# Moving normalisation work from GPSIMD to VectorE, splitting the next batch's x preparation into stages, and re-ordering the attention/FFN pipeline

A Trainium2 kernel in raw Bass, reviewed for correctness before it was run.

## The reference

~~~python
import numpy as np
import jax
import jax.numpy as jnp
def _softmax(x, axis=-1):
    return jax.nn.softmax(x, axis=axis)
def _gelu(x):
    return jax.nn.gelu(x, approximate=True)
def _silu(x):
    return jax.nn.silu(x)
def _sigmoid(x):
    return jax.nn.sigmoid(x)
def _layernorm(x, axis=-1, eps=1e-05):
    m = jnp.mean(x, axis=axis, keepdims=True)
    v = jnp.var(x, axis=axis, keepdims=True)
    return (x - m) / jnp.sqrt(v + eps)
def _scatter_add(tgt, idx, src, axis=0):
    return tgt.at[idx].add(src)
def _segment_sum(src, seg, n):
    return jax.ops.segment_sum(src, seg, n)
kernel_name = 'mk_sandwich_d1_jaxref_r4_3d54b5'
def setup_inputs(seed: int=0):
    np.random.seed(seed)
    _w = jnp.asarray
    def _L0_attn_setup():
        import jax, jax.numpy as jnp
        import numpy as np
        D_M = 256
        D_K = 256
        D_V = 256
        key = jax.random.key(seed)
        k1, k2, k3 = jax.random.split(key, 3)
        t = jax.random.normal(k1, (4, 512, D_M), dtype=jnp.float32)
        W_qkv = jax.random.normal(k2, (2 * D_K + D_V, D_M), dtype=jnp.float32) * (1.0 / np.sqrt(D_M))
        b_qkv = jax.random.normal(k3, (2 * D_K + D_V,), dtype=jnp.float32) * 0.01
        return {'t': t, 'W_qkv': W_qkv, 'b_qkv': b_qkv}
    _L0_attn_in = _L0_attn_setup()
    def _L0_ffn_setup():
        import jax, jax.numpy as jnp
        import numpy as np
        DIM = 256
        HIDDEN = 768
        SCALE = 1.0 / 127.0
        def _dequant(w_int, dtype):
            return w_int.astype(dtype) * jnp.asarray(SCALE, dtype)
        key = jax.random.key(seed)
        k_x, k_g, k_u, k_d = jax.random.split(key, 4)
        x = jax.random.normal(k_x, (4, 512, DIM), dtype=jnp.float32)
        w_gate = jax.random.randint(k_g, (HIDDEN, DIM), -127, 128, dtype=jnp.int32)
        w_up = jax.random.randint(k_u, (HIDDEN, DIM), -127, 128, dtype=jnp.int32)
        w_down = jax.random.randint(k_d, (DIM, HIDDEN), -127, 128, dtype=jnp.int32)
        return {'x': x, 'w_gate': w_gate, 'w_up': w_up, 'w_down': w_down}
    _L0_ffn_in = _L0_ffn_setup()
    _d = {'L0_attn_t': _L0_attn_in['t'], 'L0_attn_W_qkv': _L0_attn_in['W_qkv'], 'L0_attn_b_qkv': _L0_attn_in['b_qkv'], 'L0_ffn_w_gate': _L0_ffn_in['w_gate'], 'L0_ffn_w_up': _L0_ffn_in['w_up'], 'L0_ffn_w_down': _L0_ffn_in['w_down']}
    _x0 = _d['L0_attn_t']
    _d['L0_attn_t'] = jax.random.normal(jax.random.fold_in(jax.random.key(seed), 1), (16, 1024, 256), dtype=_x0.dtype)
    del _x0
    return _d
def reference(L0_attn_t, L0_attn_W_qkv, L0_attn_b_qkv, L0_ffn_w_gate, L0_ffn_w_up, L0_ffn_w_down):
    def _L0_attn_ref(t, W_qkv, b_qkv):
        import jax, jax.numpy as jnp
        import numpy as np
        D_M = 256
        D_K = 256
        D_V = 256
        qkv = jnp.einsum('bnd,ed->bne', t, W_qkv) + b_qkv
        Q = qkv[:, :, :D_K]
        K = qkv[:, :, D_K:2 * D_K]
        V = qkv[:, :, 2 * D_K:]
        scores = jnp.einsum('bqd,bkd->bqk', Q, K) / jnp.sqrt(jnp.float32(D_K)).astype(Q.dtype)
        attn = jax.nn.softmax(scores, axis=-1)
        return jnp.einsum('bqk,bkv->bqv', attn, V)
    def _L0_ffn_ref(x, w_gate, w_up, w_down):
        import jax, jax.numpy as jnp
        import numpy as np
        DIM = 256
        HIDDEN = 768
        SCALE = 1.0 / 127.0
        def _dequant(w_int, dtype):
            return w_int.astype(dtype) * jnp.asarray(SCALE, dtype)
        wg = _dequant(w_gate, x.dtype)
        wu = _dequant(w_up, x.dtype)
        wd = _dequant(w_down, x.dtype)
        gate = jnp.einsum('bsd,hd->bsh', x, wg)
        up = jnp.einsum('bsd,hd->bsh', x, wu)
        h = jax.nn.silu(gate) * up
        return jnp.einsum('bsh,dh->bsd', h, wd)
    x = L0_attn_t
    x = x + _layernorm(_L0_attn_ref(_layernorm(x, axis=-1), L0_attn_W_qkv, L0_attn_b_qkv), axis=-1)
    x = x + _layernorm(_L0_ffn_ref(_layernorm(x, axis=-1), L0_ffn_w_gate, L0_ffn_w_up, L0_ffn_w_down), axis=-1)
    return x
_drawn_inputs = setup_inputs
def setup_inputs(seed=0):
    import zlib
    import numpy as np
    out = dict(_drawn_inputs(seed))
    spreads = {}
    factors = {}
    for name, (base, spread) in spreads.items():
        noise = np.random.default_rng([zlib.crc32(name.encode()), seed]).standard_normal(out[name].shape)
        drawn = base * np.exp(spread * noise) if base else spread * noise
        out[name] = jnp.asarray(drawn.astype(out[name].dtype))
    for name, factor in factors.items():
        out[name] = (out[name] * factor).astype(out[name].dtype)
    return out
~~~

## The kernel before

This version passed the check below.

~~~python
import concourse.bass as bass
from concourse import mybir
from contextlib import ExitStack
B, N, D, F = 16, 1024, 256, 768
NT = N // 128
NC = F // 128
EPS = 1e-5
SCALE = 1.0 / 127.0
class Queues:
    def __init__(self):
        self.ops = {e: [] for e in ("pe", "act", "dve", "pool", "sp")}
        self.count = {}
    def put(self, engine, fn, waits=(), sig=None, step=1):
        got = None
        if sig is not None:
            self.count[sig] = self.count.get(sig, 0) + step
            got = (sig, self.count[sig])
        self.ops[engine].append((fn, [w for w in waits if w is not None], sig, step))
        return got
    def play(self, engine, handle, sems, part, seen, *args):
        for fn, waits, sig, step in part:
            for name, value in waits:
                if seen.get(name, 0) < value:
                    handle.wait_ge(sems[name], value)
                    seen[name] = value
            inst = fn(handle, *args)
            if sig is not None:
                inst.then_inc(sems[sig], step)
def sandwich(nc, x_d, wqkv_d, b_d, wg_d, wu_d, wd_d, out_d):
    f32 = mybir.dt.float32
    f32r = mybir.dt.float32r
    i32 = mybir.dt.int32
    ALU = mybir.AluOpType
    ACT = mybir.ActivationFunctionType
    AX = mybir.AxisListType
    ctx = ExitStack()
    with ctx:
        def sb(name, shape, dt=f32):
            return ctx.enter_context(nc.sbuf_tensor(name, shape, dt))
        def pb(name, shape):
            return ctx.enter_context(nc.psum_tensor(name, shape, f32))
        X = [sb(f"X{i}", [128, NT, D]) for i in range(2)]
        xh, xl = sb("xh", [128, NT, D], f32r), sb("xl", [128, NT, D], f32r)
        xTh, xTl = sb("xTh", [128, 2, N], f32r), sb("xTl", [128, 2, N], f32r)
        zTh, zTl = sb("zTh", [128, 2, N], f32r), sb("zTl", [128, 2, N], f32r)
        P = sb("P", [128, 3, N])
        PTh, PTl = sb("PTh", [128, NT, 512], f32r), sb("PTl", [128, NT, 512], f32r)
        oTh, oTl = sb("oTh", [128, 2, 512], f32r), sb("oTl", [128, 2, 512], f32r)
        yTh, yTl = sb("yTh", [128, 2, 512], f32r), sb("yTl", [128, 2, 512], f32r)
        xn = sb("xn", [128, 4, D])
        yt = sb("yt", [128, 4, D])
        yn = sb("yn", [128, 4, D])
        hf = sb("hf", [128, 2, 512])
        ft = sb("ft", [128, 4, D])
        Ah, Al = sb("Ah", [128, 2, D], f32r), sb("Al", [128, 2, D], f32r)
        Vh, Vl = sb("Vh", [128, 2, D], f32r), sb("Vl", [128, 2, D], f32r)
        Gh, Gl = sb("Gh", [128, 2, F], f32r), sb("Gl", [128, 2, F], f32r)
        Uh, Ul = sb("Uh", [128, 2, F], f32r), sb("Ul", [128, 2, F], f32r)
        Wh, Wl = sb("Wh", [128, NC, D], f32r), sb("Wl", [128, NC, D], f32r)
        cb = sb("cb", [128, 2])
        bq = sb("bq", [128, 2])
        b1 = sb("b1", [1, 3 * D])
        bvb = sb("bvb", [128, D])
        one1 = sb("one1", [1, 128])
        ones = sb("ones", [128, 1])
        mhalf = sb("mhalf", [128, NT])
        ident = sb("ident", [128, 128])
        fl = sb("fl", [128, 8])
        flag = sb("flag", [1, 1], i32)
        st1, mv1, rs1 = sb("st1", [128, NT, 6]), sb("mv1", [128, NT, 2]), sb("rs1", [128, NT])
        st2, mv2, rs2 = sb("st2", [128, 4, 6]), sb("mv2", [128, 4, 2]), sb("rs2", [128, 4])
        st3, mv3, rs3 = sb("st3", [128, 4, 6]), sb("mv3", [128, 4, 2]), sb("rs3", [128, 4])
        st4, mv4, rs4 = sb("st4", [128, 4, 6]), sb("mv4", [128, 4, 2]), sb("rs4", [128, 4])
        nmx = sb("nmx", [128, 4])
        rsum = sb("rsum", [128, 8])
        rinv = sb("rinv", [128, 8])
        SB = [pb("S0", [128, 1024]), pb("S1", [128, 1024])]
        TB = [pb("T0", [128, 512]), pb("T1", [128, 512])]
        OB = [pb("O0", [128, 512]), pb("O1", [128, 512])]
        q = Queues()
        put = q.put
        sfree = [(), ()]
        tfree = [(), ()]
        ofree = [(), ()]
        tturn = [0]
        def tbank():
            i = tturn[0] % 2
            tturn[0] += 1
            return i
        def f(ap):
            return ap.bitcast(f32)
        def split(src, hi, lo, ready, after=(), bias=None):
            if bias is None:
                h = put("act", lambda e: e.activation(hi, src, ACT.Copy), [ready, *after], "a_hi")
                l = put("dve", lambda e: e.tensor_tensor(out=lo, in0=src, in1=f(hi), op=ALU.subtract),
                        [ready, h, *after], "v_lo")
            else:
                h = put("act", lambda e: e.activation(hi, src, ACT.Identity, bias=bias), [ready, *after], "a_hi")
                l = put("dve", lambda e: e.scalar_tensor_tensor(out=lo, in0=src, scalar=bias, in1=f(hi),
                                                               op0=ALU.add, op1=ALU.subtract),
                        [ready, h, *after], "v_lo")
            return h, l
        def mm3(pe, out, pairs):
            terms = []
            for sh, sl, mh, ml in pairs:
                terms += [(sh, mh), (sh, ml), (sl, mh)]
            for i, (s, m) in enumerate(terms):
                last = pe.matmul(out, s, m, start=(i == 0), stop=(i == len(terms) - 1))
            return last
        wq_s = X[1][:, 0:6, :]
        P2 = P[:, :, :].rearrange("p a b -> p (a b)")
        g_i = P2[:, 0:6 * D].bitcast(i32).rearrange("p (c d) -> p c d", d=D)
        u_i = P2[:, 6 * D:12 * D].bitcast(i32).rearrange("p (c d) -> p c d", d=D)
        g_f = P2[:, 0:6 * D].rearrange("p (c d) -> p c d", d=D)
        u_f = P2[:, 6 * D:12 * D].rearrange("p (c d) -> p c d", d=D)
        d_t = [yt[:, 0:3, :].rearrange("p a b -> p (a b)"), yn[:, 0:3, :].rearrange("p a b -> p (a b)")]
        l_w = put("sp", lambda e: e.dma_start(wq_s, wqkv_d.rearrange("(c p) d -> p c d", p=128)), (), "d_wqkv", 16)
        l_b = put("sp", lambda e: e.dma_start(b1[:, :], b_d.rearrange("(a n) -> a n", a=1)), (), "d_bias", 16)
        loads = {}
        def load_x(b, after=()):
            loads[b] = put("sp", lambda e: e.dma_start(X[b % 2][:, :, :], x_d[b, :, :].rearrange("(p t) d -> p t d", t=NT)),
                           after, f"d_x{b % 2}", 16)
        load_x(0)
        l_g = put("sp", lambda e: e.dma_start(g_i, wg_d.rearrange("(c p) d -> p c d", p=128)), (), "d_g", 16)
        l_u = put("sp", lambda e: e.dma_start(u_i, wu_d.rearrange("(c p) d -> p c d", p=128)), (), "d_u", 16)
        for i in range(2):
            l_d = put("sp", lambda e, i=i: e.dma_start(d_t[i].bitcast(i32), wd_d[i * 128:(i + 1) * 128, :]), (), "d_d", 16)
        c_id = put("pool", lambda e: e.memset(ident[:, :], 0.0), (), "p_const")
        c_id = put("pool", lambda e: e.affine_select(out=ident[:, :], in_=ident[:, :], compare_op=ALU.not_equal,
                                                     fill=1.0, base=0, pattern=[[-1, 128]], channel_multiplier=1),
                   [c_id], "p_const")
        c_on = put("pool", lambda e: e.memset(ones[:, :], 1.0), (), "p_const")
        c_on = put("pool", lambda e: e.memset(one1[:, :], 1.0), (), "p_const")
        c_on = put("pool", lambda e: e.memset(mhalf[:, :], -0.5), (), "p_const")
        for di in range(2):
            k = tbank()
            m = put("pe", lambda e, di=di, k=k, **_: [
                e.matmul(TB[k][:, 0:D], wq_s[:, c, di * 128:(di + 1) * 128], wq_s[:, 2 + c, :],
                         start=(c == 0), stop=(c == 1)) for c in range(2)][-1],
                    [l_w, *tfree[k]], "t_w")
            h = put("act", lambda e, di=di, k=k: e.activation(Ah[:, di, :], TB[k][:, 0:D], ACT.Copy, scale=1.0 / 16), [m], "a_hi")
            l = put("dve", lambda e, di=di, k=k: e.scalar_tensor_tensor(
                out=Al[:, di, :], in0=TB[k][:, 0:D], scalar=1.0 / 16, in1=f(Ah[:, di, :]),
                op0=ALU.mult, op1=ALU.subtract), [m, h], "v_lo")
            tfree[k] = (h, l)
        A_ok = (h, l)
        k = tbank()
        for c in range(2):
            m = put("pe", lambda e, c=c, k=k, **_: e.matmul(TB[k][:, c:c + 1], b1[0:1, c * 128:(c + 1) * 128], one1[0:1, 0:1],
                                                            start=True, stop=True), [l_b, c_on, *tfree[k]], "t_w")
        v0 = put("dve", lambda e, k=k: e.tensor_copy(bq[:, :], TB[k][:, 0:2]), [m], "v_w")
        tfree[k] = (v0,)
        k = tbank()
        for dj in range(2):
            m = put("pe", lambda e, dj=dj, k=k, **_: [
                e.matmul(TB[k][:, dj:dj + 1], wq_s[:, 2 + c, dj * 128:(dj + 1) * 128], bq[:, c:c + 1],
                         start=(c == 0), stop=(c == 1)) for c in range(2)][-1],
                    [l_w, v0, *tfree[k]], "t_w")
        m = put("pe", lambda e, k=k, **_: e.matmul(TB[k][:, 256:512], one1[0:1, :], b1[0:1, 2 * D:3 * D], start=True, stop=True),
                [c_on], "t_w")
        v1 = put("dve", lambda e, k=k: e.tensor_scalar(cb[:, :], TB[k][:, 0:2], scalar1=1.0 / 16, scalar2=None, op0=ALU.mult),
                 [m], "v_w")
        v2 = put("dve", lambda e, k=k: e.tensor_copy(bvb[:, :], TB[k][:, 256:512]), [m], "v_w")
        tfree[k] = (v2,)
        bias_ok = v2
        def transposed(blocks, out_h, out_l, ready, after=()):
            k = tbank()
            n = len(blocks)
            m = put("pe", lambda e, k=k, **_: [
                e.transpose(TB[k][:, j * 128:(j + 1) * 128], blk, ident[:, :]) for j, blk in enumerate(blocks)][-1],
                    [*ready, *tfree[k]], "t_tr")
            src = TB[k][:, 0:n * 128]
            if len(out_h.shape) == 3:
                src = src.rearrange("p (a b) -> p a b", a=out_h.shape[1])
            h, l = split(src, out_h, out_l, m, after)
            tfree[k] = (h, l)
            return m, (h, l)
        for di in range(2):
            _, V_ok = transposed([wq_s[:, 4 + c, di * 128:(di + 1) * 128] for c in range(2)],
                                 Vh[:, di, :], Vl[:, di, :], [l_w, c_id])
        w_end = V_ok
        def norm_stats(src, st, mv, waits):
            a = put("dve", lambda e: e.bn_stats(st, src), waits, "v_st")
            return put("dve", lambda e: e.bn_aggr(mv, st), [a], "v_mv")
        def inv_std(rs, mv, eps, waits, sig):
            a = put("pool", lambda e: e.tensor_scalar(rs, mv, scalar1=eps, scalar2=None, op0=ALU.add), waits, sig)
            return put("pool", lambda e: e.tensor_tensor(out=rs, in0=rs, in1=mhalf[:, 0:rs.shape[1]], op=ALU.pow),
                       [a, c_on], sig)
        last = {}
        def stats1(b):
            X_ = X[b % 2]
            for t in range(NT):
                m = norm_stats(X_[:, t, :], st1[:, t, :], mv1[:, t, :], [loads[b], last.get("xhat")])
            last["rs1"] = inv_std(rs1[:, :], mv1[:, :, 1], EPS, [m], "p_rs1")
        def xhat(b):
            X_ = X[b % 2]
            for t in range(NT):
                s = t % 4
                n = put("pool", lambda e, t=t, s=s: e.tensor_scalar(
                    xn[:, s, :], X_[:, t, :], scalar1=mv1[:, t, 0:1], scalar2=rs1[:, t:t + 1],
                    op0=ALU.subtract, op1=ALU.mult), [last["rs1"], last.get(f"xn{s}"), last.get(f"xnT{s}")], "p_xn")
                h = put("act", lambda e, t=t, s=s: e.activation(xh[:, t, :], xn[:, s, :], ACT.Copy),
                        [n, last.get("PV")], "a_xh")
                l = put("pool", lambda e, t=t, s=s: e.tensor_tensor(out=xl[:, t, :], in0=xn[:, s, :], in1=f(xh[:, t, :]),
                                                                   op=ALU.subtract), [n, h, last.get("PV")], "p_xl")
                last[f"xn{s}"] = l
                if t % 2 == 1:
                    for dd in range(1):
                        m, ok = transposed(
                            [xn[:, (t - 1) % 4, 0:128], xn[:, s, 0:128], xn[:, (t - 1) % 4, 128:256], xn[:, s, 128:256]],
                            xTh[:, :, (t - 1) * 128:(t + 1) * 128], xTl[:, :, (t - 1) * 128:(t + 1) * 128],
                            [n, c_id], [last.get("S")])
                        last[f"xnT{s}"] = last[f"xnT{(t - 1) % 4}"] = m
                        last["xT"] = ok
            last["xhat"] = l
        def zproj(b, g):
            for dj in range(2):
                k = tbank()
                m = put("pe", lambda e, k=k, dj=dj, **_: mm3(e, TB[k][:, :], [
                    (Ah[:, di, dj * 128:(dj + 1) * 128], Al[:, di, dj * 128:(dj + 1) * 128],
                     xTh[:, di, g * 512:(g + 1) * 512], xTl[:, di, g * 512:(g + 1) * 512]) for di in range(2)]),
                        [*A_ok, *last["xT"], *tfree[k]], "t_z")
                h, l = split(TB[k][:, :], zTh[:, dj, g * 512:(g + 1) * 512], zTl[:, dj, g * 512:(g + 1) * 512],
                             m, [bias_ok, last.get("S")], bias=cb[:, dj:dj + 1])
                tfree[k] = (h, l)
            last[f"z{g}"] = (h, l)
        def scores(b, g, t):
            i = (4 * g + t)
            k, col = i % 2, i * 128
            m = None
            for half in range(2):
                m = put("pe", lambda e, half=half, **_: mm3(e, SB[k][:, half * 512:(half + 1) * 512], [
                    (zTh[:, dj, col:col + 128], zTl[:, dj, col:col + 128],
                     xTh[:, dj, half * 512:(half + 1) * 512], xTl[:, dj, half * 512:(half + 1) * 512]) for dj in range(2)]),
                        [*last[f"z{g}"], *last["xT"], *sfree[k]], "t_S")
            last["S"] = m
            c = i % 4
            x = put("dve", lambda e: e.tensor_reduce(nmx[:, c:c + 1], SB[k][:, :], axis=AX.X, op=ALU.max, negate=True),
                    [m, last.get(f"exp{c}")], "v_max")
            last[f"max{i}"] = x
            last[f"Sm{i}"] = m
        def expo(b, g, t):
            i = 4 * g + t
            k, c, pbuf = i % 2, i % 4, i % 3
            e_ = put("act", lambda e: e.activation(P[:, pbuf, :], SB[k][:, :], ACT.Exp, bias=nmx[:, c:c + 1],
                                                  accum_out=rsum[:, i:i + 1]),
                     [last[f"max{i}"], last.get(f"PT{pbuf}"), last.get("wprep"), last.get(f"rinv{g}")], "a_exp")
            sfree[k] = (e_,)
            last[f"exp{c}"] = e_
            last[f"e{i}"] = e_
        def ptrans(b, g, t):
            i = 4 * g + t
            pbuf = i % 3
            for half in range(2):
                m, ok = transposed([P[:, pbuf, (4 * half + j) * 128:(4 * half + j + 1) * 128] for j in range(4)],
                                   PTh[:, 4 * half:4 * half + 4, t * 128:(t + 1) * 128],
                                   PTl[:, 4 * half:4 * half + 4, t * 128:(t + 1) * 128],
                                   [last[f"e{i}"]], [last.get("PV"), last.get("DN")])
            last[f"PT{pbuf}"] = m
            last["PTok"] = ok
        def pv(b, g):
            last[f"rinv{g}"] = put("dve", lambda e: e.reciprocal(rinv[:, 4 * g:4 * g + 4], rsum[:, 4 * g:4 * g + 4]),
                                   [last[f"e{4 * g + 3}"], last.get(f"Y{g}")], "v_rinv")
            for dh in range(2):
                m = put("pe", lambda e, dh=dh, **_: mm3(e, OB[dh][:, :], [
                    (xh[:, kt, dh * 128:(dh + 1) * 128], xl[:, kt, dh * 128:(dh + 1) * 128],
                     PTh[:, kt, :], PTl[:, kt, :]) for kt in range(NT)]),
                        [*last["PTok"], last["xhat"], *ofree[dh]], "t_PV")
                last[f"PVm{dh}"] = m
            last["PV"] = m
        def pv_out(b, g):
            for dh in range(2):
                h, l = split(OB[dh][:, :], oTh[:, dh, :], oTl[:, dh, :], last[f"PVm{dh}"], [last.get("Yp")])
                ofree[dh] = (h, l)
            last["oT"] = (h, l)
        def ymm(b, g, ts, banks):
            X_ = X[b % 2]
            for t0 in ts[::2]:
                pair = []
                for t in (t0, t0 + 1):
                    out, free, setfree = banks(t)
                    m = put("pe", lambda e, t=t, out=out, **_: mm3(e, out, [
                        (oTh[:, dh, t * 128:(t + 1) * 128], oTl[:, dh, t * 128:(t + 1) * 128],
                         Vh[:, dh, :], Vl[:, dh, :]) for dh in range(2)]),
                            [*last["oT"], *V_ok, *free], "t_Y")
                    pair.append((t, out))
                last["Yp"] = m
                for t, out in pair:
                    i = 4 * g + t
                    y = put("dve", lambda e, t=t, i=i, out=out: e.scalar_tensor_tensor(
                        out=yt[:, t, :], in0=out, scalar=rinv[:, i:i + 1], in1=bvb[:, :], op0=ALU.mult, op1=ALU.add),
                            [m, last[f"rinv{g}"], last.get(f"yadd{t}"), last.get("wprep"), bias_ok], "v_y")
                    last[f"Y{g}"] = y
                    last[f"mv2_{t}"] = norm_stats(yt[:, t, :], st2[:, t, :], mv2[:, t, :], [y, last.get(f"yadd{t}")])
                setfree(y)
        def ynorm(b, g, ts):
            X_ = X[b % 2]
            for t in ts:
                i = 4 * g + t
                r = inv_std(rs2[:, t:t + 1], mv2[:, t, 1:2], EPS, [last[f"mv2_{t}"]], "p_rs2")
                n = put("pool", lambda e, t=t: e.tensor_scalar(
                    yt[:, t, :], yt[:, t, :], scalar1=mv2[:, t, 0:1], scalar2=rs2[:, t:t + 1],
                    op0=ALU.subtract, op1=ALU.mult), [r], "p_yn")
                a = put("pool", lambda e, t=t, i=i: e.tensor_tensor(out=X_[:, i, :], in0=X_[:, i, :], in1=yt[:, t, :], op=ALU.add),
                        [n, last["xhat_of"][b]], "p_x2")
                last[f"yadd{t}"] = a
                mv = norm_stats(X_[:, i, :], st3[:, t, :], mv3[:, t, :], [a, last.get(f"yn{t}")])
                r = inv_std(rs3[:, t:t + 1], mv3[:, t, 1:2], EPS, [mv], "p_rs3")
                n = put("pool", lambda e, t=t, i=i: e.tensor_scalar(
                    yn[:, t, :], X_[:, i, :], scalar1=mv3[:, t, 0:1], scalar2=rs3[:, t:t + 1],
                    op0=ALU.subtract, op1=ALU.mult), [r, last.get(f"ynT{t}")], "p_yn2")
                last[f"yn{t}"] = n
        def ytrans(b, g):
            for t in (1, 3):
                m, ok = transposed(
                    [yn[:, t - 1, 0:128], yn[:, t, 0:128], yn[:, t - 1, 128:256], yn[:, t, 128:256]],
                    yTh[:, :, (t - 1) * 128:(t + 1) * 128], yTl[:, :, (t - 1) * 128:(t + 1) * 128],
                    [last[f"yn{t}"]], [last.get("GU")])
                last[f"ynT{t}"] = last[f"ynT{t - 1}"] = m
            last["yT"] = ok
        def ffn_mm(e, out, three, pairs):
            terms = []
            for (sh, sl), (mh, ml), weights_move in pairs:
                terms += [(sh, mh)]
                terms += [(sl, mh)] if weights_move or three else []
                terms += [(sh, ml)] if three or not weights_move else []
            for i, (s, m) in enumerate(terms):
                last_ = e.matmul(out, s, m, start=(i == 0), stop=(i == len(terms) - 1))
            return last_
        def gate_up(b, g, c):
            k = c % 2
            for n, (wh, wl) in enumerate(((Gh, Gl), (Uh, Ul))):
                m = put("pe", lambda e, three, n=n, wh=wh, wl=wl: ffn_mm(e, SB[k][:, n * 512:(n + 1) * 512], three, [
                    ((wh[:, di, c * 128:(c + 1) * 128], wl[:, di, c * 128:(c + 1) * 128]),
                     (yTh[:, di, :], yTl[:, di, :]), False) for di in range(2)]),
                        [*last["yT"], *sfree[k]], "t_GU")
                if n == 0:
                    s = put("act", lambda e: e.activation(hf[:, k, :], SB[k][:, 0:512], ACT.Silu, scale=SCALE),
                            [m, last.get(f"hl{k}"), last.get(f"hh{k}")], "a_silu")
            last["GU"] = m
            p = put("dve", lambda e: e.scalar_tensor_tensor(out=hf[:, k, :], in0=SB[k][:, 512:1024], scalar=SCALE,
                                                            in1=hf[:, k, :], op0=ALU.mult, op1=ALU.mult), [m, s], "v_h")
            sfree[k] = (s, p)
            hh = put("act", lambda e: e.activation(PTh[:, c, :], hf[:, k, :], ACT.Copy),
                     [p, last["PV"], last.get("DN")], "a_hh")
            hl = put("dve", lambda e: e.tensor_tensor(out=PTl[:, c, :], in0=hf[:, k, :], in1=f(PTh[:, c, :]), op=ALU.subtract),
                     [p, hh, last["PV"], last.get("DN")], "v_hl")
            last[f"hh{k}"], last[f"hl{k}"] = hh, hl
            last["hT"] = (hh, hl)
        def down(b, g):
            X_ = X[b % 2]
            done, outs = [], {}
            for t in range(4):
                k = t // 2
                out = OB[k][:, (t % 2) * 256:(t % 2) * 256 + 256]
                m = put("pe", lambda e, three, t=t, out=out: ffn_mm(e, out, three, [
                    ((PTh[:, c, t * 128:(t + 1) * 128], PTl[:, c, t * 128:(t + 1) * 128]),
                     (Wh[:, c, :], Wl[:, c, :]), True) for c in range(NC)]),
                        [*last["hT"], *ofree[k]], "t_DN")
                last["DN"] = m
                outs[t] = out
                if t % 2 == 0:
                    continue
                for u in (t - 1, t):
                    mv = norm_stats(outs[u], st4[:, u, :], mv4[:, u, :], [m, last.get(f"fn{u}")])
                    r = inv_std(rs4[:, u:u + 1], mv4[:, u, 1:2], EPS * 127.0 * 127.0, [mv, last.get(f"fn{u}")], "p_rs4")
                    done.append((m, r, outs[u]))
            for t in range(4):
                i, k = 4 * g + t, t // 2
                m, r, out = done[t]
                n = put("dve", lambda e, t=t, out=out: e.tensor_scalar(
                    ft[:, t, :], out, scalar1=mv4[:, t, 0:1], scalar2=rs4[:, t:t + 1],
                    op0=ALU.subtract, op1=ALU.mult), [m, r, last.get(f"fadd{t}")], "v_f")
                last[f"fn{t}"] = n
                a = put("pool", lambda e, t=t, i=i: e.tensor_tensor(out=X_[:, i, :], in0=X_[:, i, :], in1=ft[:, t, :], op=ALU.add),
                        [n], "p_out")
                last[f"fadd{t}"] = a
                if t % 2 == 1:
                    ofree[k] = (n,)
            o = put("sp", lambda e: e.dma_start(out_d[b, :, :].rearrange("(p t) d -> p t d", t=NT)[:, 4 * g:4 * g + 4, :],
                                               X_[:, 4 * g:4 * g + 4, :]), [a], f"d_out{b % 2}", 16)
            last[f"out{b % 2}"] = o
        def t_banks():
            pair = {}
            def banks(t):
                if t % 2 == 0:
                    pair["k"] = tbank()
                    free = tfree[pair["k"]]
                else:
                    free = ()
                k = pair["k"]
                def setfree(y):
                    tfree[k] = (y,)
                return TB[k][:, (t % 2) * 256:(t % 2) * 256 + 256], free, setfree
            return banks
        def s_banks(k):
            def banks(t):
                def setfree(y):
                    sfree[k] = (y,)
                return SB[k][:, t * 256:(t + 1) * 256], (sfree[k] if t in (0, 2) else ()), setfree
            return banks
        last["xhat_of"] = {}
        stats1(0)
        xhat(0)
        last["xhat_of"][0] = last["rs1"]
        zproj(0, 0)
        zproj(0, 1)
        cg = put("dve", lambda e: e.tensor_copy(g_f, g_i), [l_g], "v_w")
        cu = put("dve", lambda e: e.tensor_copy(u_f, u_i), [l_u], "v_w")
        for i in range(2):
            cd = put("dve", lambda e, i=i: e.tensor_copy(d_t[i], d_t[i].bitcast(i32)), [l_d], "v_w")
        for wf, h_, l_, ok in ((g_f, Gh, Gl, cg), (u_f, Uh, Ul, cu)):
            for di in range(2):
                for c0 in (0, 3):
                    m, w_ok = transposed([wf[:, c0 + j, di * 128:(di + 1) * 128] for j in range(3)],
                                         h_[:, di, c0 * 128:(c0 + 3) * 128], l_[:, di, c0 * 128:(c0 + 3) * 128], [ok, c_id])
        for c0 in range(0, NC, 2):
            m, w_ok = transposed([d_t[j % 2][:, (c0 + j // 2) * 128:(c0 + j // 2 + 1) * 128] for j in range(4)],
                                 Wh[:, c0:c0 + 2, :], Wl[:, c0:c0 + 2, :], [cd, c_id])
        last["wprep"] = m
        for n, w in enumerate((Gl, Ul, Wl)):
            r = put("dve", lambda e, n=n, w=w: e.tensor_reduce(fl[:, n:n + 1], f(w[:, :, :]), axis=AX.XY, op=ALU.max,
                                                               apply_absolute_value=True), [*w_ok], "v_w")
        r = put("dve", lambda e: e.tensor_reduce(fl[:, 3:4], fl[:, 0:3], axis=AX.X, op=ALU.max), [r], "v_w")
        r = put("dve", lambda e: e.tensor_scalar(fl[:, 4:5], fl[:, 3:4], scalar1=0.0, scalar2=None, op0=ALU.not_equal), [r], "v_w")
        k = tbank()
        m = put("pe", lambda e, k=k, **_: e.matmul(TB[k][0:1, 0:1], fl[:, 4:5], ones[:, 0:1], start=True, stop=True),
                [r, c_on, *tfree[k]], "t_w")
        fl_ok = put("dve", lambda e, k=k: e.tensor_copy(flag[0:1, 0:1], TB[k][0:1, 0:1]), [m], "v_w")
        tfree[k] = (fl_ok,)
        load_x(1, [last["wprep"]])
        n_prologue = len(q.ops["pe"])
        for b in range(B):
            scores(b, 0, 0)
            if b:
                down(b - 1, 1)
                if b + 1 < B:
                    load_x(b + 1, [last[f"out{(b + 1) % 2}"]])
            expo(b, 0, 0)
            for t in (1, 2, 3):
                scores(b, 0, t)
                ptrans(b, 0, t - 1)
                expo(b, 0, t)
            scores(b, 1, 0)
            ptrans(b, 0, 3)
            expo(b, 1, 0)
            scores(b, 1, 1)
            expo(b, 1, 1)
            pv(b, 0)
            pv_out(b, 0)
            ptrans(b, 1, 0)
            scores(b, 1, 2)
            ptrans(b, 1, 1)
            expo(b, 1, 2)
            scores(b, 1, 3)
            ptrans(b, 1, 2)
            expo(b, 1, 3)
            banks = s_banks(0)
            ymm(b, 0, (0, 1), banks)
            ptrans(b, 1, 3)
            ymm(b, 0, (2, 3), banks)
            pv(b, 1)
            ynorm(b, 0, range(4))
            if b + 1 < B:
                stats1(b + 1)
                last["xhat_of"][b + 1] = last["rs1"]
            ytrans(b, 0)
            gate_up(b, 0, 0)
            gate_up(b, 0, 1)
            pv_out(b, 1)
            ymm(b, 1, range(4), t_banks())
            ynorm(b, 1, range(4))
            for c in range(2, NC):
                gate_up(b, 0, c)
            if b + 1 < B:
                xhat(b + 1)
                zproj(b + 1, 0)
            down(b, 0)
            ytrans(b, 1)
            for c in range(NC):
                gate_up(b, 1, c)
            if b + 1 < B:
                zproj(b + 1, 1)
        down(B - 1, 1)
        sems = {n: ctx.enter_context(nc.semaphore(n)) for n in q.count}
        block = ctx.enter_context(nc.Block())
        @block.sync
        def _(e):
            q.play("sp", e, sems, q.ops["sp"], {})
            for s in ("d_out0", "d_out1"):
                e.wait_ge(sems[s], q.count[s])
        @block.gpsimd
        def _(e):
            q.play("pool", e, sems, q.ops["pool"], {})
        @block.scalar
        def _(e):
            q.play("act", e, sems, q.ops["act"], {})
        @block.vector
        def _(e):
            q.play("dve", e, sems, q.ops["dve"], {})
        @block.tensor
        def _(e):
            def run(part, seen, three):
                for fn, waits, sig, step in part:
                    for name, value in waits:
                        if seen.get(name, 0) < value:
                            e.wait_ge(sems[name], value)
                            seen[name] = value
                    inst = fn(e, three=three)
                    if sig is not None:
                        inst.then_inc(sems[sig], step)
            seen = {}
            run(q.ops["pe"][:n_prologue], seen, None)
            e.wait_ge(sems[fl_ok[0]], fl_ok[1])
            wide = e.value_load(flag[0:1, 0:1], min_val=0, max_val=128)
            with e.If(wide == 0):
                run(q.ops["pe"][n_prologue:], dict(seen), False)
            with e.Else():
                run(q.ops["pe"][n_prologue:], dict(seen), True)
_INS = ["L0_attn_t", "L0_attn_W_qkv", "L0_attn_b_qkv", "L0_ffn_w_gate", "L0_ffn_w_up", "L0_ffn_w_down"]
def kernel(**inputs):
    import numpy as _np
    import concourse.bacc as _bacc
    from concourse import mybir as _mybir
    from concourse.bass_utils import run_bass_kernel_spmd as _run
    nc = _bacc.Bacc("TRN2", target_bir_lowering=False, num_devices=1)
    arrays, args = {}, []
    for name in _INS:
        a = _np.ascontiguousarray(inputs[name])
        arrays[f"in_{name}"] = a
        args.append(nc.dram_tensor(f"in_{name}", a.shape, _mybir.dt.from_np(a.dtype), kind="ExternalInput").ap())
    out = nc.dram_tensor("out_x", (B, N, D), _mybir.dt.float32, kind="ExternalOutput").ap()
    sandwich(nc, *args, out)
    r = _run(nc, [arrays], core_ids=[0])
    return r.results[0]["out_x"]
~~~

## The change

The change balances the engines and shortens stalls on the tensor engine. Row normalisations move to VectorE with batched inverse-std steps, while the FFN residual subtraction moves to GPSIMD. The next batch's x is normalised early into a full eight-tile `xn`; the first two of its four transpose steps borrow idle score banks, and its hi/lo split waits until the current P·V product has finished with `xh` and `xl`. P·V is issued in two half-K steps so that the first step waits for `PTok0` and not for `PTok1`, and so that the y transposes can slip in between.

~~~diff
--- before.py
+++ after.py
@@ -46,9 +46,9 @@
         P = sb("P", [128, 3, N])
         PTh, PTl = sb("PTh", [128, NT, 512], f32r), sb("PTl", [128, NT, 512], f32r)
         oTh, oTl = sb("oTh", [128, 2, 512], f32r), sb("oTl", [128, 2, 512], f32r)
         yTh, yTl = sb("yTh", [128, 2, 512], f32r), sb("yTl", [128, 2, 512], f32r)
-        xn = sb("xn", [128, 4, D])
+        xn = sb("xn", [128, NT, D])
         yt = sb("yt", [128, 4, D])
         yn = sb("yn", [128, 4, D])
         hf = sb("hf", [128, 2, 512])
         ft = sb("ft", [128, 4, D])
@@ -99,14 +99,14 @@
                 l = put("dve", lambda e: e.scalar_tensor_tensor(out=lo, in0=src, scalar=bias, in1=f(hi),
                                                                op0=ALU.add, op1=ALU.subtract),
                         [ready, h, *after], "v_lo")
             return h, l
-        def mm3(pe, out, pairs):
+        def mm3(pe, out, pairs, start=True, stop=True):
             terms = []
             for sh, sl, mh, ml in pairs:
                 terms += [(sh, mh), (sh, ml), (sl, mh)]
             for i, (s, m) in enumerate(terms):
-                last = pe.matmul(out, s, m, start=(i == 0), stop=(i == len(terms) - 1))
+                last = pe.matmul(out, s, m, start=(start and i == 0), stop=(stop and i == len(terms) - 1))
             return last
         wq_s = X[1][:, 0:6, :]
         P2 = P[:, :, :].rearrange("p a b -> p (a b)")
         g_i = P2[:, 0:6 * D].bitcast(i32).rearrange("p (c d) -> p c d", d=D)
@@ -162,19 +162,24 @@
                  [m], "v_w")
         v2 = put("dve", lambda e, k=k: e.tensor_copy(bvb[:, :], TB[k][:, 256:512]), [m], "v_w")
         tfree[k] = (v2,)
         bias_ok = v2
-        def transposed(blocks, out_h, out_l, ready, after=()):
-            k = tbank()
+        def transposed(blocks, out_h, out_l, ready, after=(), bank=None):
+            if bank is None:
+                k = tbank()
+                ps, free = TB[k], tfree[k]
+            else:
+                k, ps, free = None, *bank
             n = len(blocks)
-            m = put("pe", lambda e, k=k, **_: [
-                e.transpose(TB[k][:, j * 128:(j + 1) * 128], blk, ident[:, :]) for j, blk in enumerate(blocks)][-1],
-                    [*ready, *tfree[k]], "t_tr")
-            src = TB[k][:, 0:n * 128]
+            m = put("pe", lambda e, **_: [
+                e.transpose(ps[:, j * 128:(j + 1) * 128], blk, ident[:, :]) for j, blk in enumerate(blocks)][-1],
+                    [*ready, *free], "t_tr")
+            src = ps[:, 0:n * 128]
             if len(out_h.shape) == 3:
                 src = src.rearrange("p (a b) -> p a b", a=out_h.shape[1])
             h, l = split(src, out_h, out_l, m, after)
-            tfree[k] = (h, l)
+            if bank is None:
+                tfree[k] = (h, l)
             return m, (h, l)
         for di in range(2):
             _, V_ok = transposed([wq_s[:, 4 + c, di * 128:(di + 1) * 128] for c in range(2)],
                                  Vh[:, di, :], Vl[:, di, :], [l_w, c_id])
@@ -189,31 +194,29 @@
         last = {}
         def stats1(b):
             X_ = X[b % 2]
             for t in range(NT):
-                m = norm_stats(X_[:, t, :], st1[:, t, :], mv1[:, t, :], [loads[b], last.get("xhat")])
+                m = norm_stats(X_[:, t, :], st1[:, t, :], mv1[:, t, :], [loads[b], last.get(f"xn{t}")])
             last["rs1"] = inv_std(rs1[:, :], mv1[:, :, 1], EPS, [m], "p_rs1")
-        def xhat(b):
+        def xnorm(b):
             X_ = X[b % 2]
             for t in range(NT):
-                s = t % 4
-                n = put("pool", lambda e, t=t, s=s: e.tensor_scalar(
-                    xn[:, s, :], X_[:, t, :], scalar1=mv1[:, t, 0:1], scalar2=rs1[:, t:t + 1],
-                    op0=ALU.subtract, op1=ALU.mult), [last["rs1"], last.get(f"xn{s}"), last.get(f"xnT{s}")], "p_xn")
-                h = put("act", lambda e, t=t, s=s: e.activation(xh[:, t, :], xn[:, s, :], ACT.Copy),
-                        [n, last.get("PV")], "a_xh")
-                l = put("pool", lambda e, t=t, s=s: e.tensor_tensor(out=xl[:, t, :], in0=xn[:, s, :], in1=f(xh[:, t, :]),
-                                                                   op=ALU.subtract), [n, h, last.get("PV")], "p_xl")
-                last[f"xn{s}"] = l
-                if t % 2 == 1:
-                    for dd in range(1):
-                        m, ok = transposed(
-                            [xn[:, (t - 1) % 4, 0:128], xn[:, s, 0:128], xn[:, (t - 1) % 4, 128:256], xn[:, s, 128:256]],
-                            xTh[:, :, (t - 1) * 128:(t + 1) * 128], xTl[:, :, (t - 1) * 128:(t + 1) * 128],
-                            [n, c_id], [last.get("S")])
-                        last[f"xnT{s}"] = last[f"xnT{(t - 1) % 4}"] = m
-                        last["xT"] = ok
-            last["xhat"] = l
+                last[f"xn{t}"] = put("dve", lambda e, t=t: e.tensor_scalar(
+                    xn[:, t, :], X_[:, t, :], scalar1=mv1[:, t, 0:1], scalar2=rs1[:, t:t + 1],
+                    op0=ALU.subtract, op1=ALU.mult), [last["rs1"], last.get(f"xl{t}"), last.get("xT_pe")], "v_xn")
+            last["xnorm_of"] = {**last.get("xnorm_of", {}), b: last[f"xn{NT - 1}"]}
+        def xsplit(b):
+            for t in range(NT):
+                h = put("act", lambda e, t=t: e.activation(xh[:, t, :], xn[:, t, :], ACT.Copy),
+                        [last[f"xn{t}"], last.get("PV")], "a_xh")
+                last[f"xl{t}"] = put("pool", lambda e, t=t: e.tensor_tensor(
+                    out=xl[:, t, :], in0=xn[:, t, :], in1=f(xh[:, t, :]), op=ALU.subtract), [h, last.get("PV")], "p_xl")
+            last["xhat"] = last[f"xl{NT - 1}"]
+        def xtrans(b, t, bank=None):
+            last["xT_pe"], last["xT"] = transposed(
+                [xn[:, t + j, d * 128:(d + 1) * 128] for d in range(2) for j in range(2)],
+                xTh[:, :, t * 128:(t + 2) * 128], xTl[:, :, t * 128:(t + 2) * 128],
+                [last[f"xn{t + 1}"], c_id], [last.get("S")], bank)
         def zproj(b, g):
             for dj in range(2):
                 k = tbank()
                 m = put("pe", lambda e, k=k, dj=dj, **_: mm3(e, TB[k][:, :], [
@@ -255,18 +258,21 @@
                 m, ok = transposed([P[:, pbuf, (4 * half + j) * 128:(4 * half + j + 1) * 128] for j in range(4)],
                                    PTh[:, 4 * half:4 * half + 4, t * 128:(t + 1) * 128],
                                    PTl[:, 4 * half:4 * half + 4, t * 128:(t + 1) * 128],
                                    [last[f"e{i}"]], [last.get("PV"), last.get("DN")])
+                last[f"PTok{half}"] = ok
             last[f"PT{pbuf}"] = m
-            last["PTok"] = ok
-        def pv(b, g):
+        def pv(b, g, between=None):
             last[f"rinv{g}"] = put("dve", lambda e: e.reciprocal(rinv[:, 4 * g:4 * g + 4], rsum[:, 4 * g:4 * g + 4]),
                                    [last[f"e{4 * g + 3}"], last.get(f"Y{g}")], "v_rinv")
             for dh in range(2):
-                m = put("pe", lambda e, dh=dh, **_: mm3(e, OB[dh][:, :], [
-                    (xh[:, kt, dh * 128:(dh + 1) * 128], xl[:, kt, dh * 128:(dh + 1) * 128],
-                     PTh[:, kt, :], PTl[:, kt, :]) for kt in range(NT)]),
-                        [*last["PTok"], last["xhat"], *ofree[dh]], "t_PV")
+                for q0 in range(0, NT, 4):
+                    if between and (dh, q0) == (1, 4):
+                        between()
+                    m = put("pe", lambda e, dh=dh, q0=q0, **_: mm3(e, OB[dh][:, :], [
+                        (xh[:, kt, dh * 128:(dh + 1) * 128], xl[:, kt, dh * 128:(dh + 1) * 128],
+                         PTh[:, kt, :], PTl[:, kt, :]) for kt in range(q0, q0 + 4)], q0 == 0, q0 == 4),
+                            [*last[f"PTok{q0 // 4}"], last["xhat"], *ofree[dh]], "t_PV")
                 last[f"PVm{dh}"] = m
             last["PV"] = m
         def pv_out(b, g):
             for dh in range(2):
@@ -292,25 +298,30 @@
                             [m, last[f"rinv{g}"], last.get(f"yadd{t}"), last.get("wprep"), bias_ok], "v_y")
                     last[f"Y{g}"] = y
                     last[f"mv2_{t}"] = norm_stats(yt[:, t, :], st2[:, t, :], mv2[:, t, :], [y, last.get(f"yadd{t}")])
                 setfree(y)
-        def ynorm(b, g, ts):
+        def ynorm(b, g, meanwhile=None):
             X_ = X[b % 2]
-            for t in ts:
+            r = inv_std(rs2[:, :], mv2[:, :, 1], EPS, [last["mv2_3"]], "p_rs2")
+            for t in range(4):
                 i = 4 * g + t
-                r = inv_std(rs2[:, t:t + 1], mv2[:, t, 1:2], EPS, [last[f"mv2_{t}"]], "p_rs2")
-                n = put("pool", lambda e, t=t: e.tensor_scalar(
+                n = put("dve", lambda e, t=t: e.tensor_scalar(
                     yt[:, t, :], yt[:, t, :], scalar1=mv2[:, t, 0:1], scalar2=rs2[:, t:t + 1],
-                    op0=ALU.subtract, op1=ALU.mult), [r], "p_yn")
-                a = put("pool", lambda e, t=t, i=i: e.tensor_tensor(out=X_[:, i, :], in0=X_[:, i, :], in1=yt[:, t, :], op=ALU.add),
-                        [n, last["xhat_of"][b]], "p_x2")
-                last[f"yadd{t}"] = a
-                mv = norm_stats(X_[:, i, :], st3[:, t, :], mv3[:, t, :], [a, last.get(f"yn{t}")])
-                r = inv_std(rs3[:, t:t + 1], mv3[:, t, 1:2], EPS, [mv], "p_rs3")
-                n = put("pool", lambda e, t=t, i=i: e.tensor_scalar(
+                    op0=ALU.subtract, op1=ALU.mult), [r], "v_yn")
+                last[f"yadd{t}"] = put("pool", lambda e, t=t, i=i: e.tensor_tensor(
+                    out=X_[:, i, :], in0=X_[:, i, :], in1=yt[:, t, :], op=ALU.add),
+                    [n, last["xnorm_of"][b]], "p_x2")
+            if meanwhile:
+                meanwhile()
+            for t in range(4):
+                i = 4 * g + t
+                mv = norm_stats(X_[:, i, :], st3[:, t, :], mv3[:, t, :], [last[f"yadd{t}"], last.get(f"yn{t}")])
+            r = inv_std(rs3[:, :], mv3[:, :, 1], EPS, [mv], "p_rs3")
+            for t in range(4):
+                i = 4 * g + t
+                last[f"yn{t}"] = put("dve", lambda e, t=t, i=i: e.tensor_scalar(
                     yn[:, t, :], X_[:, i, :], scalar1=mv3[:, t, 0:1], scalar2=rs3[:, t:t + 1],
-                    op0=ALU.subtract, op1=ALU.mult), [r, last.get(f"ynT{t}")], "p_yn2")
-                last[f"yn{t}"] = n
+                    op0=ALU.subtract, op1=ALU.mult), [r, last.get(f"ynT{t}")], "v_yn2")
         def ytrans(b, g):
             for t in (1, 3):
                 m, ok = transposed(
                     [yn[:, t - 1, 0:128], yn[:, t, 0:128], yn[:, t - 1, 128:256], yn[:, t, 128:256]],
@@ -342,10 +353,10 @@
                                                             in1=hf[:, k, :], op0=ALU.mult, op1=ALU.mult), [m, s], "v_h")
             sfree[k] = (s, p)
             hh = put("act", lambda e: e.activation(PTh[:, c, :], hf[:, k, :], ACT.Copy),
                      [p, last["PV"], last.get("DN")], "a_hh")
-            hl = put("dve", lambda e: e.tensor_tensor(out=PTl[:, c, :], in0=hf[:, k, :], in1=f(PTh[:, c, :]), op=ALU.subtract),
-                     [p, hh, last["PV"], last.get("DN")], "v_hl")
+            hl = put("pool", lambda e: e.tensor_tensor(out=PTl[:, c, :], in0=hf[:, k, :], in1=f(PTh[:, c, :]), op=ALU.subtract),
+                     [p, hh, last["PV"], last.get("DN")], "p_hl")
             last[f"hh{k}"], last[f"hl{k}"] = hh, hl
             last["hT"] = (hh, hl)
         def down(b, g):
             X_ = X[b % 2]
@@ -393,17 +404,20 @@
                     tfree[k] = (y,)
                 return TB[k][:, (t % 2) * 256:(t % 2) * 256 + 256], free, setfree
             return banks
         def s_banks(k):
+            first, ys = sfree[k], []
             def banks(t):
                 def setfree(y):
-                    sfree[k] = (y,)
-                return SB[k][:, t * 256:(t + 1) * 256], (sfree[k] if t in (0, 2) else ()), setfree
+                    ys.append(y)
+                    sfree[k] = tuple(ys)
+                return SB[k][:, t * 256:(t + 1) * 256], first, setfree
             return banks
-        last["xhat_of"] = {}
         stats1(0)
-        xhat(0)
-        last["xhat_of"][0] = last["rs1"]
+        xnorm(0)
+        xsplit(0)
+        for t in range(0, NT, 2):
+            xtrans(0, t)
         zproj(0, 0)
         zproj(0, 1)
         cg = put("dve", lambda e: e.tensor_copy(g_f, g_i), [l_g], "v_w")
         cu = put("dve", lambda e: e.tensor_copy(u_f, u_i), [l_u], "v_w")
@@ -430,12 +444,13 @@
         tfree[k] = (fl_ok,)
         load_x(1, [last["wprep"]])
         n_prologue = len(q.ops["pe"])
         for b in range(B):
+            more = b + 1 < B
             scores(b, 0, 0)
             if b:
                 down(b - 1, 1)
-                if b + 1 < B:
+                if more:
                     load_x(b + 1, [last[f"out{(b + 1) % 2}"]])
             expo(b, 0, 0)
             for t in (1, 2, 3):
                 scores(b, 0, t)
@@ -446,41 +461,47 @@
             expo(b, 1, 0)
             scores(b, 1, 1)
             expo(b, 1, 1)
             pv(b, 0)
+            if more:
+                stats1(b + 1)
+                xnorm(b + 1)
             pv_out(b, 0)
             ptrans(b, 1, 0)
             scores(b, 1, 2)
             ptrans(b, 1, 1)
             expo(b, 1, 2)
             scores(b, 1, 3)
             ptrans(b, 1, 2)
             expo(b, 1, 3)
-            banks = s_banks(0)
-            ymm(b, 0, (0, 1), banks)
+            ymm(b, 0, range(4), s_banks(0))
             ptrans(b, 1, 3)
-            ymm(b, 0, (2, 3), banks)
-            pv(b, 1)
-            ynorm(b, 0, range(4))
-            if b + 1 < B:
-                stats1(b + 1)
-                last["xhat_of"][b + 1] = last["rs1"]
-            ytrans(b, 0)
+            if more:
+                free = sfree[1]
+                for j in range(2):
+                    xtrans(b + 1, 2 * j, (SB[1][:, j * 512:(j + 1) * 512], free))
+                    sfree[1] = (*sfree[1], *last["xT"])
+            ynorm(b, 0)
+            pv(b, 1, between=lambda: ytrans(b, 0))
+            pv_out(b, 1)
             gate_up(b, 0, 0)
             gate_up(b, 0, 1)
-            pv_out(b, 1)
+            if more:
+                xsplit(b + 1)
             ymm(b, 1, range(4), t_banks())
-            ynorm(b, 1, range(4))
-            for c in range(2, NC):
+            gate_up(b, 0, 2)
+            ynorm(b, 1)
+            for c in range(3, NC):
                 gate_up(b, 0, c)
-            if b + 1 < B:
-                xhat(b + 1)
+            if more:
+                xtrans(b + 1, 4)
+                xtrans(b + 1, 6)
                 zproj(b + 1, 0)
             down(b, 0)
             ytrans(b, 1)
             for c in range(NC):
                 gate_up(b, 1, c)
-            if b + 1 < B:
+            if more:
                 zproj(b + 1, 1)
         down(B - 1, 1)
         sems = {n: ctx.enter_context(nc.semaphore(n)) for n in q.count}
         block = ctx.enter_context(nc.Block())
~~~

## The check

The check is the build for the chip, then a run in the instruction-level simulator with its race detector on. The run must end, and the outputs must be finite and agree with the reference within bounds. The ways it can end:

A. it passes
B. a data race: two accesses to the same memory (SBUF, PSUM or DRAM) that nothing orders, a PSUM bank conflict among them
C. a semaphore race: a wait that different increments can meet, or an increment or clear that is not ordered with a wait and can change what the wait sees
D. deadlock or hang: instructions wait on each other for ever, whether the build finds the cycle, the simulator stops, or the run times out
E. NaN or inf turns up in an output or on the way
F. wrong values: finite, but they differ from the reference by more than the check allows
G. a read of memory that was never written or still holds another tile's data, or an access out of bounds
H. the build refuses the kernel: no space, an operand or instruction that the hardware rules do not allow, or a check of the builder such as low-precision accumulation
I. the chip stops the program with an error

## The review, before the run

**Deadlock.** Every wait passed to `put` is a value returned by an earlier `put`, and each engine plays its list in trace order. The trace is therefore a valid serial order. `between=lambda: ytrans(b, 0)` also follows this rule, because `ynorm(b, 0)` is queued before `pv(b, 1)`.

**Score banks lent to `xtrans`.** This place deserves the least trust.
- The two transposes take the two halves of `SB[1]`, one 2 KiB bank each, and wait on `free = sfree[1]`. That is the exp of i=7, which itself waits for the max.
- Both split pairs are then appended: `sfree[1] = (*sfree[1], *last["xT"])`. `gate_up(b, 0, 1)`, the next user, waits for all of them.
- ACT and DVE reads of one bank stay ordered, since `lo` waits for `h`.
- `xTh`/`xTl` are overwritten after `last["S"]`, which by then is `scores(b, 1, 3)`. Earlier `zproj` reads precede it on PE.

**`s_banks(0)`.** `first` is the exp of i=6. Tiles 0 and 1 use bank 0, tiles 2 and 3 bank 1, so dropping the wait on y1 before t=2 creates no bank conflict. `gate_up(b, 0, 0)` waits for both `ys`.

**`xn`.**
- DVE writes it; PE, ACT and GPSIMD read it.
- `xnorm(b+1)` waits for `xl{t}`, which waited for ACT's `h`, and for `xT_pe`, the last of batch b's four transposes on in-order `t_tr`.
- `xtrans` waits for `xn{t+1}`, which covers tile t on the same counter.

**`mv1`, `rs1`.** `stats1` waits for the previous `xn{t}`. `inv_std` waits for tile 7's `bn_aggr`, which follows the previous `xn7`, so `rs1` is free.

**`xh`, `xl`.** `xsplit(b+1)` is queued after `pv(b, 1)` and waits for that `PV`. The next `pv` waits for `last["xhat"]`, the last `p_xl`, and each `xl` waited for its `h`.

**Split P·V.**
- Start is set only at `q0 == 0` and stop only at `q0 == 4`; the term order is unchanged.
- `PTok0` and `PTok1` cover their halves over all four t through in-order `a_hi`/`v_lo`.
- Transposes inside the open group go to `TB`, not `OB[1]`, so its accumulation bits are untouched. The Trainium skill's "PSUM — Partial Sum Buffer" limits `first_mm` clearing to one bank.
- `last["PV"]` is set only at the end, before any `gate_up`.

**`PTl` now has DVE and GPSIMD writers.**
- `ptrans` waits for `DN`, and `down` waits for `hT`, which holds the last `p_hl`.
- `hl` waits for `PV` and `DN`, so both directions are ordered through PE.
- `hf` is reused only after `hl{k}` and `hh{k}`.

**`ynorm`.**
- `rs2` is rewritten after `mv2_3`, which waited for `yadd3`, which waited for the last `v_yn`.
- `rs3` and `mv3` are guarded by the previous `yn{t}`.
- The residual add waits for `xnorm_of[b]`, so DVE has finished reading X.
- `yn` waits for `ynT{t}`. `yT` is overwritten after `GU`, the last gate/up matmul of the preceding group.
- The first writes of `yt` wait for `wprep`, and `yn` writes follow them on DVE, so the staged down-projection weights are safe.

**`oT`.** The earlier `pv_out(b, 1)` waits for `Yp` of `ymm(b, 0)`.

**X and DMA.** `stats1(b+1)` runs earlier but still waits for `loads[b+1]`. The reload of X waits for the second output DMA's count, which needs both DMAs complete.

**Space.** `xn` grows by 4 KiB. The total is about 198 KiB per partition against roughly 208 usable. PSUM remains eight banks.

**Python binding.** New lambdas in loops bind `t`, `i`, `dh` and `q0`; `ps` is local to each call. No reader of `PTok` or `xhat_of` remains.

**Shapes and numerics.** `xtrans` block order matches `[128, 2, 256]`. `inv_std` gets `[128, 4]` operands and `mhalf[:, 0:4]`. The moved operations remain fp32 with the same formulas, and `xl` already wrote f32r from GPSIMD.

Chances: A 90, B 4, C 1, D 1, E 0.5, F 1.5, G 0.5, H 1, I 0.5.

Forecast: A

## The result

The version passed the check.

## Why

The version passed, and the order in which the operations are queued explains it. `last[...]` is read when an operation is queued, so moving a stage can silently change which batch's value it waits for.

**Splitting `xn` from `xh`/`xl`.** `xnorm(b + 1)` may run before `pv(b, 1)` because P·V reads `xh` and `xl`, not `xn`, and `xn` now has eight tiles. `xsplit(b + 1)` is queued after `pv(b, 1)`, so its `last.get("PV")` is the product that last reads the old `xh`/`xl`. Queued before it, `xsplit` would have waited only for `pv(b, 0)`. `pv(b, 1)` would then have waited for `last["xhat"]` of the next batch, and multiplied the wrong rows.

**Transposes of the next x.** `xtrans(b + 1, ...)` comes after all of batch b's scores, so `last["S"]` covers every read of the old `xTh`/`xTl`. Each of the first two calls takes one half, `SB[1][:, j * 512:(j + 1) * 512]`. That is 512 fp32 columns, one whole bank, so PE can fill the second half while ACT and DVE read the first. Within a bank, `split` makes DVE wait for ACT (`[ready, h, *after]`).

The loan is covered twice. `ptrans(b, 1, 3)` has already made PE wait for the exp of i=7. The first two gate/up chunks wait for `last["yT"]`, whose `a_hi` and `v_lo` counts are later than those of these transposes.

**P·V in two steps.** `q0 == 0, q0 == 4` gives start to the first step only and stop to the second only. Left at the default start, the second step would clear the written bits and overwrite the sum over the first four key tiles. On a chip the outputs would be finite and wrong. Step q0 waits for `PTok{q0 // 4}`, and the in-order `a_hi` and `v_lo` counts also cover the earlier t. The `ytrans` queued inside the open group of `OB[1]` writes `TB` banks. The Trainium skill's page "PSUM — Partial Sum Buffer" limits the clearing of written bits to the bank written.

**`hl` on GPSIMD.** `PTl` now has writers on two engines. `hl` waits for `last["PV"]`, and P·V waited for the DVE splits. In the other direction, `ptrans` waits for `DN`, and `down` waits for `hT`, which holds the `p_hl` count. `hf` is reused only after `last.get(f"hl{k}")`. Without that kept wait, ACT could rewrite `hf` under the GPSIMD read.

**Counters.** Each operation that changed engine also got its own name: `v_xn`, `v_yn`, `v_yn2`, `p_hl`. Every semaphore still has increments from one engine or one DMA stream, so an engine's count names one point in its stream. Adding GPSIMD increments to a DVE counter would have broken this.

**Batched inverse std.** One `inv_std` over `rs2[:, :]` waits for `mv2_3`. The `v_mv` count is in order, so it covers tiles 0 to 2. A wait for tile 0 alone would have let GPSIMD read `mv2` too early. `rs3` works in the same way with the last `mv`. `rs1` also waits for the last aggregate, and the old `rs1` is free because tile 7's `bn_stats` waits for the previous `xn7`.

**Not settled.** No version with a wait removed is shown, so the slips above are not run. Which of the doubled waits the simulator's detector relied on is not shown either. PE takes one of two branches on `wide`, and the result does not say which; the other branch was built but its values were not checked by this run. Whether the change is faster is not shown.

## On a chip

The code picks a PE branch from `flag`, which depends on how f32r rounds the integer weights, so a chip that rounds them otherwise could run the branch the simulator did not. The Trainium skill's page "PSUM — Partial Sum Buffer" says that a cleared accumulation group raises no error on the chip, so the split P·V should be compared with a reference there as well. No chip run is shown.

## The review in hindsight

The forecast was right. The deciding steps followed the trace order: "`xsplit(b+1)` is queued after `pv(b, 1)` and waits for that `PV`", and "Start is set only at `q0 == 0` and stop only at `q0 == 4`". Both check the places where a small move or, on a chip, a default start would have given finite wrong numbers.

The choice of least trusted place was weaker. The review gave that to the loan of `SB[1]` and rested it partly on `sfree[1] = (*sfree[1], *last["xT"])`. In this order the added counts are redundant. Chunk 0 of `gate_up` already waits for `yT`, whose `a_hi` and `v_lo` values are higher, and the `seen` test then drops the lower waits. The place of `xsplit` and the split P·V have less behind them and deserved that label more.

The review also did not say outright that each renamed semaphore has one incrementing engine, although several of its in-order arguments rest on that. Nor did it mention that one run takes only one of the two branches on `wide`.

## What to carry to other kernels

When a stage moves in a queue-building kernel, look up again what each recorded wait means at its new place: which batch, which group, and whether the last reader has been queued yet. When an accumulation is cut into pieces, check that only the first piece starts it, and that work queued in between writes other PSUM banks. When an operation changes engine, give it a counter of its own and re-check every buffer that now has writers or readers on two engines.
